# Attention phase: both layer norms' final step moved from Vector to Scalar, one head-sum level moved from Tensor to Vector, stage order rearranged; first row gather waits per group

A Trainium2 kernel in raw Bass, reviewed for correctness before it was run.

## The reference

~~~python
import numpy as np
import jax
import jax.numpy as jnp
def _softmax(x, axis=-1):
    return jax.nn.softmax(x, axis=axis)
def _gelu(x):
    return jax.nn.gelu(x, approximate=True)
def _silu(x):
    return jax.nn.silu(x)
def _sigmoid(x):
    return jax.nn.sigmoid(x)
def _layernorm(x, axis=-1, eps=1e-05):
    m = jnp.mean(x, axis=axis, keepdims=True)
    v = jnp.var(x, axis=axis, keepdims=True)
    return (x - m) / jnp.sqrt(v + eps)
def _scatter_add(tgt, idx, src, axis=0):
    return tgt.at[idx].add(src)
def _segment_sum(src, seg, n):
    return jax.ops.segment_sum(src, seg, n)
kernel_name = 'mk_flamingo_gated_d1_seqx_r4_4b00b1'
def setup_inputs(seed: int=0):
    np.random.seed(seed)
    _w = jnp.asarray
    def _rec_inputs():
        import jax
        import jax.numpy as jnp
        _rk = jax.random.key(seed)
        x = -0.0002928 + 1 * jax.random.normal(jax.random.fold_in(_rk, 1), (8, 256, 512), jnp.float32)
        _lenS = 256 - jax.random.randint(jax.random.fold_in(_rk, 7), (8,), 0, max(1, 256 // 4) + 1, jnp.int32)
        _lenS2 = 256 - jax.random.randint(jax.random.fold_in(_rk, 8), (8,), 0, max(1, 256 // 4) + 1, jnp.int32)
        fside_S2_0 = -0.00337071 + 1.01897 * jax.random.normal(jax.random.fold_in(_rk, 11), (256,), jnp.float32)
        _ctx_2048P = jax.random.normal(jax.random.fold_in(_rk, 12), (8, 16, 512), jnp.float32)
        _ctx_2048c = jax.random.dirichlet(jax.random.fold_in(_rk, 512), 0.3 * jnp.ones((16,), jnp.float32), (8, 256))
        _ctx_2048t = jnp.einsum('bsk,bkd->bsd', _ctx_2048c, _ctx_2048P)
        _ctx_2048t = _ctx_2048t * jax.lax.rsqrt(jnp.mean(jnp.square(_ctx_2048t)) + 1e-12) * 0.953939
        ctx_2048 = 0.000675642 + 1.00031 * (_ctx_2048t + 0.3 * jax.random.normal(jax.random.fold_in(_rk, 612), (8, 256, 512), jnp.float32))
        _g = jax.random.normal(jax.random.fold_in(_rk, 9001), (2, 1), jnp.float32)
        _g = jnp.sign(_g) * jnp.maximum(jnp.abs(_g), 1.0) + (_g == 0) * 1.0
        g_xattn = _g[0]
        g_ffn = _g[1]
        return (x, fside_S2_0, ctx_2048, g_xattn, g_ffn)
    x, fside_S2_0, ctx_2048, g_xattn, g_ffn = _rec_inputs()
    def _L0_xattn_setup():
        import jax, jax.numpy as jnp
        import numpy as np
        key = jax.random.key(seed)
        ks = jax.random.split(key, 5)
        B, D, L, NH = (2, 256, 512, 8)
        H = D // NH
        return {'v': jax.random.normal(ks[0], (B, D, L), jnp.float32), 'k': jax.random.normal(ks[1], (H, L), jnp.float32) * 0.1, 'bias': jax.random.normal(ks[2], (D,), jnp.float32), 'x1': jax.random.normal(ks[3], (B, D, L), jnp.float32), 'x2': jax.random.normal(ks[4], (B, D, L), jnp.float32), 'num_heads': NH}
    _L0_xattn_all = _L0_xattn_setup()
    _L0_xattn_in = {k: v for k, v in _L0_xattn_all.items() if k in ('k',)}
    del _L0_xattn_all
    def _L0_ffn_setup():
        import jax, jax.numpy as jnp
        import numpy as np
        SEQ, BS, H, I, E = (512, 4, 512, 1024, 8)
        key = jax.random.key(seed)
        ks = jax.random.split(key, 5)
        s = 0.02
        return {'hidden_states': jax.random.normal(ks[0], (SEQ, BS, H), dtype=jnp.float32), 'router_w': jax.random.normal(ks[1], (H, E), dtype=jnp.float32) * s, 'gate_w': jax.random.normal(ks[2], (E, H, I), dtype=jnp.float32) * s, 'up_w': jax.random.normal(ks[3], (E, H, I), dtype=jnp.float32) * s, 'down_w': jax.random.normal(ks[4], (E, I, H), dtype=jnp.float32) * s}
    _L0_ffn_all = _L0_ffn_setup()
    _L0_ffn_in = {k: v for k, v in _L0_ffn_all.items() if k in ('router_w', 'gate_w', 'up_w', 'down_w')}
    del _L0_ffn_all
    return {'x': x, 'fside_S2_0': fside_S2_0, 'ctx_2048': ctx_2048, 'g_xattn': g_xattn, 'g_ffn': g_ffn, 'L0_xattn_k': _L0_xattn_in['k'], 'L0_ffn_router_w': _L0_ffn_in['router_w'], 'L0_ffn_gate_w': _L0_ffn_in['gate_w'], 'L0_ffn_up_w': _L0_ffn_in['up_w'], 'L0_ffn_down_w': _L0_ffn_in['down_w']}
def reference(x, fside_S2_0, ctx_2048, g_xattn, g_ffn, L0_xattn_k, L0_ffn_router_w, L0_ffn_gate_w, L0_ffn_up_w, L0_ffn_down_w):
    import jax
    import jax.numpy as jnp
    def _L0_xattn_ref(v, k, bias, x1, x2, num_heads):
        import jax, jax.numpy as jnp
        import numpy as np
        B, D, L = v.shape
        H = D // num_heads
        fft_size = 2 * L
        vr = v.reshape(B, H, num_heads, L)
        x1r = x1.reshape(B, H, num_heads, L)
        x2r = x2.reshape(B, H, num_heads, L)
        kv = vr[:, :, :, None, :] * x2r[:, :, None, :, :]
        k_f = jnp.fft.rfft(k.astype(jnp.float32), n=fft_size)
        y = jnp.fft.irfft(jnp.fft.rfft(kv, n=fft_size) * k_f[None, :, None, None, :], n=fft_size)[..., :L]
        skip = bias.astype(jnp.float32).reshape(H, num_heads)[None, :, :, None, None]
        y = y + kv * skip
        out = jnp.einsum('bhijl,bhil->bhjl', y, x1r)
        return out.reshape(B, D, L)
    def _L0_ffn_ref(hidden_states, router_w, gate_w, up_w, down_w):
        import jax, jax.numpy as jnp
        import numpy as np
        SEQ, BS, H, I, E = (512, 4, 512, 1024, 8)
        router_logits = jnp.einsum('sbh,he->sbe', hidden_states, router_w)
        routing_indices = jnp.argmax(router_logits, axis=-1)
        routing_weights = jax.nn.sigmoid(jnp.max(router_logits, axis=-1))
        out = jnp.zeros_like(hidden_states)
        for e in range(E):
            mask = (routing_indices == e)[..., None]
            g = jnp.einsum('sbh,hi->sbi', hidden_states, gate_w[e])
            u = jnp.einsum('sbh,hi->sbi', hidden_states, up_w[e])
            y = jnp.einsum('sbi,ih->sbh', jax.nn.silu(g) * u, down_w[e])
            out = out + jnp.where(mask, y, jnp.zeros((), out.dtype))
        return out
    x = x + jnp.tanh(g_xattn[0]) * _L0_xattn_ref(_layernorm(x, axis=-1), L0_xattn_k, fside_S2_0, ctx_2048, ctx_2048, 8)
    x = x + jnp.tanh(g_ffn[0]) * _L0_ffn_ref(_layernorm(x, axis=-1), L0_ffn_router_w, L0_ffn_gate_w, L0_ffn_up_w, L0_ffn_down_w)
    return x
_drawn_inputs = setup_inputs
def setup_inputs(seed=0):
    import zlib
    import numpy as np
    out = dict(_drawn_inputs(seed))
    spreads = {}
    factors = {'L0_ffn_router_w': 4.076,
     'L0_ffn_gate_w': 3.901,
     'L0_ffn_up_w': 3.817,
     'L0_ffn_down_w': 3.818}
    for name, (base, spread) in spreads.items():
        noise = np.random.default_rng([zlib.crc32(name.encode()), seed]).standard_normal(out[name].shape)
        drawn = base * np.exp(spread * noise) if base else spread * noise
        out[name] = jnp.asarray(drawn.astype(out[name].dtype))
    for name, factor in factors.items():
        out[name] = (out[name] * factor).astype(out[name].dtype)
    return out
~~~

## The kernel before

This version passed the check below.

Parts that the change does not touch are left out, as marked.

~~~python
import concourse.bass as bass
from concourse import mybir
from contextlib import ExitStack
def flamingo_layer_kernel(
    nc: bass.Bass,
    x_rows: bass.AP,
    ctx_cols: bass.AP,
    skip: bass.AP,
    g_xattn: bass.AP,
    g_ffn: bass.AP,
    k: bass.AP,
    router_w: bass.AP,
    gate_w: bass.AP,
    up_w: bass.AP,
    down_w: bass.AP,
    out: bass.AP,
):
    f32 = mybir.dt.float32
    f32r = mybir.dt.float32r
    i32 = mybir.dt.int32
    ALU = mybir.AluOpType
    ACT = mybir.ActivationFunctionType
    AX = mybir.AxisListType.X
    P = 128
    G, _, L = x_rows.shape
    H = k.shape[0]
    J = 8
    NB = P // (2 * J)
    LB = L // P
    COL = NB * J * J
    E, _, I = gate_w.shape
    IB = I // P
    TILES = G + E - 1
    EPS = 1e-5
    assert 2 * (G - 2) >= TILES + 2
    NOBODY = 2 * G * P
    KPAD = P + L
    CH = 4
    CW = LB * I // CH
    MW = CH * CW
    kpad = nc.dram_tensor("kpad", [H, KPAD], f32)
    strips = nc.dram_tensor("strips", [H, P, L], f32)
    x2_dram = nc.dram_tensor("x2_dram", [G, P, L], f32)
    sorted_x = nc.dram_tensor("sorted_x", [2 * (G - 2) * P, L + 1], f32)
# ... lines 45 to 66 left out
    pos = put("pos", [P, G], i32)
    tile_q = put("tile_q", [1, TILES], i32)
    load_e = put("load_e", [1, E], i32)
    end_q = put("end_q", [1, E], i32)
    mark_pool = put("mark_pool", [P, 3])
    mark_dve = put("mark_dve", [P, 1])
    n_used = put("n_used", [1, 2], i32)
    stats = put("stats", [P, 6])
    mv1 = put("mv1", [P, 2])
    ve1 = put("ve1", [P, 1])
    sd1 = put("sd1", [P, 1])
    rs1 = put("rs1", [P, 1])
    mv2 = put("mv2", [P, 2])
    ve2 = put("ve2", [P, 1])
    sd2 = put("sd2", [P, 1])
    rs2 = put("rs2", [P, 1])
    raw_at = place[0]
    raw = put("raw", [P, CH, CW])
    gate_at = place[0]
    gate = put("gate", [P, 4 * MW], f32r)
    place[0] += 4 * G
    up_at = place[0]
    up = put("up", [P, 4 * MW], f32r)
    down_at = place[0]
    down_hi = put("down_hi", [P, MW], f32r)
    down_lo = put("down_lo", [P, MW], f32r)
    xs = put("xs", [P, L + 1])
    xT_raw = put("xT_raw", [P, LB * P])
    xT_hi = put("xT_hi", [P, LB, P], f32r)
# ... lines 96 to 111 left out
    kv_lo = put("kv_lo", [P, 2, 2, LB * COL], f32r, att)
    prod = put("prod", [P, 2, J + 1, LB * P], f32, att)
    t_raw = put("t_raw", [P, 2, L], f32, att)
    t_hi = put("t_hi", [P, 2, 2, L], f32r, att)
    t_lo = put("t_lo", [P, 2, 2, L], f32r, att)
    x_in = put("x_in", [P, 2, L], f32, att)
    x_res = put("x_res", [P, 2, L], f32, att)
    xn = put("xn", [P, L], f32, att)
    xn2 = put("xn2", [P, L], f32, att)
    xn2T = put("xn2T", [P, LB, P], f32, att)
    vT = put("vT", [P, 2, LB * P], f32, att)
# ... lines 123 to 154 left out
    with ctx:
        def sem(name):
            return ctx.enter_context(nc.semaphore(name))
        psum = [ctx.enter_context(nc.psum_tensor(f"bank{n}", [P, 512], f32)) for n in range(4)]
        pairs = [ctx.enter_context(nc.psum_tensor(f"pair{n}", [P, 1024], f32)) for n in range(2)]
# ... lines 160 to 170 left out
        s_tanh = sem("s_tanh")
        s_x = [sem(f"s_x{n}") for n in range(2)]
        s_c = [sem(f"s_c{n}") for n in range(2)]
        s_cK = [sem(f"s_cK{n}") for n in range(2)]
        s_r = [sem(f"s_r{n}") for n in range(2)]
        s_t = sem("s_t")
        s_x2st = [sem(f"s_x2st{n}") for n in range(2)]
        s_xnc = sem("s_xnc")
        s_wraw = [sem(f"s_wraw{n}") for n in range(CH)]
        s_whi = sem("s_whi")
        s_var1 = sem("s_var1")
        s_sd1 = sem("s_sd1")
        s_xn = sem("s_xn")
        s_vtr = sem("s_vtr")
        s_vT = sem("s_vT")
        s_thi = sem("s_thi")
        s_tlo = sem("s_tlo")
        s_kv = sem("s_kv")
        s_khi = sem("s_khi")
        s_klo = sem("s_klo")
        s_skip = sem("s_skip")
        s_skv = sem("s_skv")
        s_skw = sem("s_skw")
        s_skp = sem("s_skp")
        s_y = sem("s_y")
        s_p = sem("s_p")
        s_add = sem("s_add")
        s_att = sem("s_att")
        s_x2 = sem("s_x2")
        s_var2 = sem("s_var2")
        s_sd2 = sem("s_sd2")
        s_xn2 = sem("s_xn2")
        s_x2tr = sem("s_x2tr")
        s_xn2T = sem("s_xn2T")
        s_log = sem("s_log")
        s_logc = sem("s_logc")
        s_ln1 = sem("s_ln1")
        s_ln2 = sem("s_ln2")
        def wait(eng, s, value):
            if isinstance(value, int) and value <= 0:
                return
            eng.wait_ge(s, value)
        def stages(eng, body):
            body(0, 0, 0)
# ... lines 215 to 235 left out
        GATE, UP, DOWN = range(3)
        def load_matrix(eng, kind, e, before=None, q_before=0):
            for c in range(CH):
                if before is not None:
                    eng.wait_ge(s_ready[before], q_before * CH + (c + 1))
                eng.dma_start(raw_chunk(kind, c), weight_chunk(kind, e, c)).then_inc(s_wraw[c], 16)
        def slot_parts(kind, slot, c):
# ... lines 243 to 247 left out
        with nc.Block() as block:
            @block.sync
            def _(eng):
                def rows(dram, g):
                    return dram[blk(g), :, :].rearrange("o p n -> (o p) n")
                def load_x(g, u, n):
                    wait(eng, s_xn, g - 1)
                    eng.dma_start(x_in[:, u, :], rows(x_rows, g)).then_inc(s_x[u], 16)
                def load_cK(g, u):
                    wait(eng, s_kv, 2 * (g - 1))
# ... lines 258 to 265 left out
                STRIP_PARTS = [range(1), range(1, 2), range(2, G // 2), range(G // 2, G)]
# ... lines 267 to 276 left out
                def store_x2(g, u):
                    eng.wait_ge(s_x2, g + 1)
                    eng.dma_start(rows(x2_dram, g), x_res[:, u, :]).then_inc(s_x2st[u], 16)
                def stage(g, u, n):
                    if known(g, lambda g: g < G - 2):
# ... lines 282 to 287 left out
                    if known(g, lambda g: g >= 2):
                        store_x2(g - 2, u)
                        eng.wait_ge(s_x2st[u], 16 * n)
                        eng.wait_ge(s_xn2, g - 1)
                    eng.dma_start(x_res[:, u, :], rows(x_rows, g)).then_inc(s_r[u], 16)
                    if isinstance(g, int) and g < 2:
                        make_strips(2 + g)
# ... lines 295 to 320 left out
            def _(eng):
# ... lines 322 to 335 left out
                def outer(g, u, n, hh):
# ... lines 337 to 344 left out
                    nc.gpsimd.tensor_tensor(
                        kv[:, hh, :].rearrange("p (a i j) -> p a i j", i=J, j=J),
                        v.unsqueeze(3).broadcast_to([P, LB * NB, J, J]),
                        c.unsqueeze(2).broadcast_to([P, LB * NB, J, J]), ALU.mult).then_inc(s_kv, 1)
                def skip_first(g, u):
                    a = LB * NB
# ... lines 351 to 353 left out
                    nc.gpsimd.tensor_tensor(
                        vc[:, :].rearrange("p (a r) -> p a r", r=2 * J),
                        vT[:, u, :].rearrange("p (a r) -> p a r", r=2 * J),
                        s_g.unsqueeze(1).broadcast_to([P, a, 2 * J]), ALU.mult).then_inc(s_skv, 1)
                    eng.wait_ge(s_skv, g + 1)
                    nc.gpsimd.tensor_tensor(vc[:, :], vc[:, :], cK[:, u, :], ALU.mult).then_inc(s_skip, 1)
                def skip_last(g, u, n):
                    eng.wait_ge(s_skw, g + 1)
                    eng.wait_ge(s_c[u], 16 * (n + 1))
                    wait(eng, s_att, g - 1)
                    nc.gpsimd.tensor_tensor(
                        prod[:, u, J, :].rearrange("p (a h j) -> p a h j", h=2, j=J),
                        cT[:, u, :].rearrange("p (a h j) -> p a h j", h=2, j=J),
                        skip_w[:, :, :].unsqueeze(3).broadcast_to([P, LB * NB, 2, J]), ALU.mult)\
                        .then_inc(s_skp, 1)
                def add_pairs(g, u, hh):
                    eng.wait_ge(s_p, (2 * g + hh + 1) * LB)
                    terms = prod[:, u, 0:J, :].rearrange("p i (a r) -> p i a r", r=2 * J)[:, :, :, hh * J:(hh + 1) * J]
                    nc.gpsimd.tensor_tensor(terms[:, 0:J // 2], terms[:, 0:J // 2], terms[:, J // 2:J], ALU.add)\
                        .then_inc(s_add, 1)
                def before_conv(g, u, n):
                    outer(g, u, n, 0)
# ... lines 376 to 382 left out
                    skip_last(g, u, n)
                    if known(g, lambda g: g < G - 1):
                        before_conv(g + 1, 1 - u, n + u)
                    add_pairs(g, u, 0)
                before_conv(0, 0, 0)
                stages(eng, stage)
                add_pairs(G - 1, 1, 1)
            @block.scalar
            def _(act):
                def root1(g):
                    act.wait_ge(s_var1, g + 1)
                    nc.scalar.activation(sd1[:, :], ve1[:, :], ACT.Sqrt).then_inc(s_sd1, 1)
                def strip_hi(g, u):
                    act.wait_ge(s_t, 16 * (g + 1))
                    wait(act, s_y, (g - 1) * 2 * LB)
                    nc.scalar.activation(t_hi[:, u, :, :], t_raw[:, :, :], ACT.Copy).then_inc(s_thi, 1)
                def v_out(g, u):
                    act.wait_ge(s_vtr, g + 1)
                    wait(act, s_kv, 2 * (g - 1))
                    wait(act, s_skip, g - 1)
                    nc.scalar.activation(vT[:, u, :], v_bank, ACT.Copy).then_inc(s_vT, 1)
                def kv_high(g, u, hh):
                    h = 2 * g + hh
                    act.wait_ge(s_kv, h + 1)
                    wait(act, s_y, (h - 3) * LB)
# ... lines 408 to 412 left out
                def root2(g):
                    act.wait_ge(s_var2, g + 1)
                    nc.scalar.activation(sd2[:, :], ve2[:, :], ACT.Sqrt).then_inc(s_sd2, 1)
                def xn2T_out(g):
                    act.wait_ge(s_x2tr, g + 1)
                    wait(act, s_log, g)
                    nc.scalar.activation(xn2T[:, :, :].rearrange("p b t -> p (b t)"), x2T_bank, ACT.Copy)\
                        .then_inc(s_xn2T, 1)
                def xn2_out(g):
                    act.wait_ge(s_xn2, g + 1)
                    nc.scalar.activation(xn_all[:, blk(g), 0:L].rearrange("p o n -> p (o n)"), xn2[:, :], ACT.Copy)\
                        .then_inc(s_xnc, 1)
                def stage(g, u, n):
                    more = known(g, lambda g: g < G - 1)
                    before = known(g, lambda g: g >= 1)
                    if known(g, lambda g: g < G - 2):
                        root1(g + 2)
                    if more:
                        kv_high(g + 1, 1 - u, 0)
                    if known(g, lambda g: g >= 2):
                        logits_out(g - 2)
                    if before:
                        root2(g - 1)
                    if more:
                        strip_hi(g + 1, 1 - u)
                        kv_high(g + 1, 1 - u, 1)
                    if known(g, lambda g: g < G - 2):
                        v_out(g + 2, u)
                    if before:
                        xn2_out(g - 1)
                        xn2T_out(g - 1)
                root1(0)
                v_out(0, 0)
                root1(1)
                v_out(1, 1)
                strip_hi(0, 0)
                kv_high(0, 0, 0)
                act.wait_ge(s_small, 64)
                nc.scalar.activation(tanh_x[:, :], tanh_x[:, :], ACT.Tanh).then_inc(s_tanh, 1)
                nc.scalar.activation(tanh_f[:, :], tanh_f[:, :], ACT.Tanh).then_inc(s_tanh, 1)
                kv_high(0, 0, 1)
                stages(act, stage)
                logits_out(G - 2)
                root2(G - 1)
                xn2T_out(G - 1)
                logits_out(G - 1)
                xn2_out(G - 1)
            @block.vector
            def _(dve):
                def norm_first(src, mv, ve, done, steps, g):
                    nc.vector.bn_stats(stats[:, :], src).then_inc(steps, 1)
                    dve.wait_ge(steps, 3 * g + 1)
                    nc.vector.tensor_copy(mark_dve[:, :], stats[:, 0:1])
                    nc.vector.bn_aggr(mv[:, :], stats[:, :]).then_inc(steps, 1)
                    dve.wait_ge(steps, 3 * g + 2)
                    nc.vector.tensor_scalar(ve[:, :], mv[:, 1:2], EPS, None, ALU.add).then_inc(done, 1)
                def norm_last(dst, src, mv, sd, rs, s_sd, done, steps, g):
                    dve.wait_ge(s_sd, g + 1)
                    nc.vector.reciprocal(rs[:, :], sd[:, :]).then_inc(steps, 1)
                    dve.wait_ge(steps, 3 * g + 3)
                    nc.vector.tensor_scalar(dst, src, mv[:, 0:1], rs[:, 0:1], ALU.subtract, ALU.mult)\
                        .then_inc(done, 1)
                def ln1(g, u, n):
                    dve.wait_ge(s_x[u], 16 * (n + 1))
                    norm_first(x_in[:, u, :], mv1, ve1, s_var1, s_ln1, g)
                    wait(dve, s_vtr, g)
                    norm_last(xn[:, :], x_in[:, u, :], mv1, sd1, rs1, s_sd1, s_xn, s_ln1, g)
                def strip_lo(g, u):
                    dve.wait_ge(s_thi, g + 1)
                    wait(dve, s_y, (g - 1) * 2 * LB)
                    nc.vector.tensor_tensor(t_lo[:, u, :, :], t_raw[:, :, :], t_hi[:, u, :, :].bitcast(f32),
                                            ALU.subtract).then_inc(s_tlo, 1)
                def kv_low(g, u, hh):
                    h = 2 * g + hh
                    dve.wait_ge(s_khi, h + 1)
                    wait(dve, s_y, (h - 3) * LB)
                    nc.vector.tensor_tensor(kv_lo[:, u, hh, :], kv[:, hh, :], kv_hi[:, u, hh, :].bitcast(f32),
                                            ALU.subtract).then_inc(s_klo, 1)
                def product(g, u, n, hh, lb):
                    h = 2 * g + hh
                    if hh == 0 and lb == 0:
# ... lines 494 to 497 left out
                    c = c[:, :, hh * J:(hh + 1) * J].unsqueeze(3).broadcast_to([P, NB, J, J])
                    dst = prod[:, u, 0:J, lb * P:(lb + 1) * P].rearrange("p i (b r) -> p b i r", r=2 * J)
                    nc.vector.tensor_tensor(dst[:, :, :, hh * J:(hh + 1) * J],
                                            y_bank[lb][:, :].rearrange("p (b i j) -> p b i j", i=J, j=J),
                                            c, ALU.mult).then_inc(s_p, 1)
                def residual(g, u, n):
                    dve.wait_ge(s_att, g + 1)
                    dve.wait_ge(s_r[u], 16 * (n + 1))
                    nc.vector.scalar_tensor_tensor(out=x_res[:, u, :], in0=att_bank, scalar=tanh_x[:, 0:1],
                                                   in1=x_res[:, u, :], op0=ALU.mult, op1=ALU.add)\
                        .then_inc(s_x2, 1)
                def ln2_first(g, u):
                    dve.wait_ge(s_x2, g + 1)
                    norm_first(x_res[:, u, :], mv2, ve2, s_var2, s_ln2, g)
                def ln2_last(g, u):
                    wait(dve, s_x2tr, g)
                    wait(dve, s_xnc, g)
                    norm_last(xn2[:, :], x_res[:, u, :], mv2, sd2, rs2, s_sd2, s_xn2, s_ln2, g)
                def skip_sum(g):
                    dve.wait_ge(s_skip, g + 1)
                    wait(dve, s_skp, g)
                    nc.vector.tensor_reduce(skip_w[:, :, :],
                                            vc[:, :].rearrange("p (a h i) -> p a h i", h=2, i=J), AX, ALU.add)\
                        .then_inc(s_skw, 1)
                def stage(g, u, n):
                    more = known(g, lambda g: g < G - 1)
                    before = known(g, lambda g: g >= 1)
                    product(g, u, n, 0, 0)
                    product(g, u, n, 0, 1)
                    if known(g, lambda g: g < G - 2):
                        ln1(g + 2, u, n + 1)
                    product(g, u, n, 0, 2)
                    if before:
                        residual(g - 1, 1 - u, n - 1 + u)
                        ln2_first(g - 1, 1 - u)
                    product(g, u, n, 0, 3)
                    if before:
                        ln2_last(g - 1, 1 - u)
                    if more:
                        kv_low(g + 1, 1 - u, 0)
                        strip_lo(g + 1, 1 - u)
                    product(g, u, n, 1, 0)
                    product(g, u, n, 1, 1)
                    if more:
                        skip_sum(g + 1)
                    product(g, u, n, 1, 2)
                    product(g, u, n, 1, 3)
                    if more:
                        kv_low(g + 1, 1 - u, 1)
                ln1(0, 0, 0)
                ln1(1, 1, 0)
                strip_lo(0, 0)
                kv_low(0, 0, 0)
                skip_sum(0)
                kv_low(0, 0, 1)
                dve.wait_ge(s_tanh, 2)
                stages(dve, stage)
                residual(G - 1, 1, G // 2 - 1)
                ln2_first(G - 1, 1)
                ln2_last(G - 1, 1)
            @block.tensor
            def _(pe):
                def transposes(bank, src, done):
                    for b in range(LB):
                        last = nc.tensor.transpose(bank[:, b * P:(b + 1) * P], src[:, b * P:(b + 1) * P],
                                                   ident[:, :])
                    last.then_inc(done, 1)
                def v_in(g):
                    pe.wait_ge(s_xn, g + 1)
                    wait(pe, s_vT, g)
                    transposes(v_bank, xn, s_vtr)
                def conv(g, u, hh, blocks):
                    h = 2 * g + hh
                    for lb in blocks:
# ... lines 572 to 580 left out
                                    y_bank[lb][:, :], t[:, u, hh, d * P:(d + 1) * P],
                                    v[:, u, hh, mb * COL:(mb + 1) * COL],
                                    start=(mb == 0 and n == 0), stop=(mb == lb and n == 2))
                        last.then_inc(s_y, 1)
                def logits_of(g):
                    pe.wait_ge(s_xn2T, g + 1)
                    wait(pe, s_logc, g)
                    for b in range(LB):
                        last = nc.tensor.matmul(log_bank, xn2T[:, b, :], router[:, b, :],
                                                start=(b == 0), stop=(b == LB - 1))
                    last.then_inc(s_log, 1)
                def sum_heads(g, u):
                    pe.wait_ge(s_add, 2 * (g + 1))
                    pe.wait_ge(s_skp, g + 1)
                    wait(pe, s_x2, g)
                    terms = [*range(J // 2), J]
                    for lb in range(LB):
                        for i in terms:
                            last = nc.tensor.matmul(att_bank[:, lb * P:(lb + 1) * P],
                                                    prod[:, u, i, lb * P:(lb + 1) * P], ident[:, :],
                                                    start=(i == 0), stop=(i == J), is_transpose=True)
                    last.then_inc(s_att, 1)
                def x2_in(g):
                    pe.wait_ge(s_xn2, g + 1)
                    wait(pe, s_xn2T, g)
                    transposes(x2T_bank, xn2, s_x2tr)
                def stage(g, u, n):
                    before = known(g, lambda g: g >= 1)
                    conv(g, u, 0, (0, 1, 2))
                    if known(g, lambda g: g >= 2):
                        logits_of(g - 2)
                    if before:
                        sum_heads(g - 1, 1 - u)
                    conv(g, u, 0, (3,))
                    conv(g, u, 1, (0, 1, 2))
                    if known(g, lambda g: g < G - 2):
                        v_in(g + 2)
                    if before:
                        x2_in(g - 1)
                    conv(g, u, 1, (3,))
                pe.wait_ge(s_const, 6)
                v_in(0)
                v_in(1)
                stages(pe, stage)
                logits_of(G - 2)
                sum_heads(G - 1, 1)
# ... lines 627 to 632 left out
        s_places = sem("s_places")
        s_sel = sem("s_sel")
        s_sorted = sem("s_sorted")
        s_scat = [sem(f"s_scat{n}") for n in range(G)]
# ... lines 637 to 652 left out
        def routing(dve):
            done = [0]
            def step(instruction):
                done[0] += 1
                instruction.then_inc(s_rt, 1)
                dve.wait_ge(s_rt, done[0])
            V = nc.vector
            ge = [P, G, E]
# ... lines 661 to 663 left out
            step(V.tensor_tensor(hot[:, :, :], cand[:, :, :], e_minus[:, :].unsqueeze(1).broadcast_to(ge),
                                 ALU.mult))
            step(V.tensor_reduce(pick[:, :], hot[:, :, :], AX, ALU.min))
            V.tensor_tensor(hot[:, :, :], e_minus[:, :].unsqueeze(1).broadcast_to(ge),
                            pick[:, :].unsqueeze(2).broadcast_to(ge), ALU.is_equal).then_inc(s_hot, 1)
            dve.wait_ge(s_cnt, 1)
            step(V.tensor_copy(total[:, :, :], psum[1][:, 0:G * E].rearrange("p (g e) -> p g e", e=E)))
            src, dst = total, scan_a
            shift = 1
            while shift < G:
                V.tensor_copy(dst[:, 0:shift, :], src[:, 0:shift, :])
                step(V.tensor_tensor(dst[:, shift:G, :], src[:, shift:G, :], src[:, 0:G - shift, :], ALU.add))
                src, dst = dst, (scan_b if dst is scan_a else scan_a)
                shift *= 2
            counts = src[:, G - 1, :]
            step(V.tensor_tensor(over[:, :, :], counts.unsqueeze(2).broadcast_to([P, E, G]),
                                 bounds[:, :].unsqueeze(1).broadcast_to([P, E, G]), ALU.is_gt))
            step(V.tensor_reduce(n_tiles[:, :], over[:, :, :], AX, ALU.add))
            step(V.tensor_scalar(n_tiles[:, 0:1], n_tiles[:, 0:1], 1.0, None, ALU.max))
            def sums(steps):
                for n, shift in enumerate((1, 2, 4)):
                    V.tensor_copy(steps[n + 1][:, 0:shift], steps[n][:, 0:shift])
                    step(V.tensor_tensor(steps[n + 1][:, shift:E], steps[n][:, shift:E],
                                         steps[n][:, 0:E - shift], ALU.add))
                return steps[3]
            end_e = sums([n_tiles, *ends])
            step(V.tensor_tensor(base_e[:, :], end_e[:, :], n_tiles[:, :], ALU.subtract))
            step(V.tensor_scalar(base_e[:, :], base_e[:, :], float(P), None, ALU.mult))
            step(V.tensor_tensor(dst[:, :, :], src[:, :, :], total[:, :, :], ALU.subtract))
            step(V.tensor_tensor(dst[:, :, :], psum[0][:, 0:G * E].rearrange("p (g e) -> p g e", e=E),
                                 dst[:, :, :], ALU.add))
            step(V.tensor_tensor(dst[:, :, :], dst[:, :, :], base_e[:, :].unsqueeze(1).broadcast_to(ge), ALU.add))
            step(V.tensor_tensor(dst[:, :, :], dst[:, :, :], hot[:, :, :], ALU.mult))
            step(V.tensor_reduce(pos_f[:, :], dst[:, :, :], AX, ALU.add))
            V.tensor_copy(pos[:, :], pos_f[:, :]).then_inc(s_pos, 1)
            dve.wait_ge(s_places, 1)
            for g in range(G):
                V.tensor_scalar(select[:, g, :], places[:, :], pos_f[:, g:g + 1], None, ALU.is_equal).then_inc(s_sel, 1)
            def low_parts(kind):
                for c in range(CH):
                    hi, lo = slot_parts(kind, 0, c)
                    dve.wait_ge(s_whi, kind * CH + c + 1)
                    V.tensor_tensor(lo, raw[:, c, :], hi.bitcast(f32), ALU.subtract).then_inc(s_ready[kind], 1)
            low_parts(GATE)
            step(V.tensor_scalar(used[:, :], n_tiles[:, :], 0.0, None, ALU.is_gt))
            rank_e = sums([used, *ranks])
            ee = [P, E, E]
            step(V.tensor_scalar(last_q[:, :], iota_e[:, :], rank_e[:, E - 1:E], -1.0, ALU.subtract, ALU.is_ge))
            step(V.tensor_scalar(last_q[:, :], last_q[:, :], end_e[:, E - 1:E], None, ALU.mult))
            step(V.tensor_scalar(rank_e[:, :], rank_e[:, :], -1.0, None, ALU.add))
            step(V.tensor_tensor(match[:, :, :], rank_e[:, :].unsqueeze(1).broadcast_to(ee),
                                 iota_e[:, :].unsqueeze(2).broadcast_to(ee), ALU.is_equal))
            step(V.tensor_tensor(match[:, :, :], match[:, :, :], used[:, :].unsqueeze(1).broadcast_to(ee),
                                 ALU.mult))
            step(V.tensor_tensor(match2[:, :, :], match[:, :, :], iota_e[:, :].unsqueeze(1).broadcast_to(ee),
                                 ALU.mult))
            step(V.tensor_reduce(sel_e[:, :], match2[:, :, :], AX, ALU.add))
            step(V.tensor_tensor(match2[:, :, :], match[:, :, :], end_e[:, :].unsqueeze(1).broadcast_to(ee),
                                 ALU.mult))
            step(V.tensor_reduce(sel_end[:, :], match2[:, :, :], AX, ALU.add))
            step(V.tensor_tensor(sel_end[:, :], sel_end[:, :], last_q[:, :], ALU.max))
            te = [P, TILES, E]
            step(V.tensor_tensor(past[:, :, :], iota_t[:, :].unsqueeze(2).broadcast_to(te),
                                 sel_end[:, :].unsqueeze(1).broadcast_to(te), ALU.is_ge))
            step(V.tensor_reduce(tq_f[:, :], past[:, :, :], AX, ALU.add))
            V.tensor_copy(load_e[:, :], sel_e[0:1, :])
            V.tensor_copy(end_q[:, :], sel_end[0:1, :])
# ... lines 731 to 771 left out
        FIRST = 5
# ... lines 773 to 783 left out
        with nc.Block() as block:
            @block.sync
            def _(eng):
# ... lines 787 to 792 left out
                load_matrix(eng, UP, second_e, GATE, 1)
                def load_three(q, before, q_before):
                    ahead = expert(q + 2)
                    load_matrix(eng, GATE, ahead, before, q_before)
# ... lines 797 to 803 left out
            def _(dve):
                def split_matrix(kind, slot, count):
                    for c in range(CH):
                        hi, lo = slot_parts(kind, slot, c)
                        dve.wait_ge(s_wraw[c], (count + 1) * 16)
                        nc.vector.tensor_copy(hi, raw[:, c, :]).then_inc(s_whi, 1)
                        dve.wait_ge(s_whi, count * CH + (c + 1))
                        nc.vector.tensor_tensor(lo, raw[:, c, :], hi.bitcast(f32), ALU.subtract)\
# ... lines 812 to 876 left out
            def _(eng):
                one = ones[:, 0:1]
                def after(place, *waits):
                    for s, value in waits:
                        wait(eng, s, value)
                    nc.gpsimd.tensor_tensor(mark_pool[:, place:place + 1], one, one, ALU.mult)
                def low_x(t):
                    eng.wait_ge(s_xT, t + 1)
                    nc.gpsimd.tensor_tensor(flat(xT_lo), xT_raw[:, :], flat(xT_hi).bitcast(f32), ALU.subtract)\
                        .then_inc(s_xlo, 1)
                    keep_numbers(t)
                def keep_numbers(t):
                    wait(eng, s_held, t)
                    nc.gpsimd.tensor_tensor(id_next[:, :], xs[:, L:L + 1], one, ALU.mult).then_inc(s_next, 1)
                def out_rows(t):
                    eng.wait_ge(s_ys, t + 1)
                    eng.wait_ge(s_x2s, 16 * (t + 1))
                    nc.gpsimd.tensor_tensor(ys[:, :], ys[:, :], x2s[:, :], ALU.add).then_inc(s_add, 1)
                    after(0, (s_add, t + 1))
                    nc.gpsimd.indirect_dma_start(
                        out=out.rearrange("g p n -> (g p) n"),
                        out_offset=bass.IndirectOffsetOnAxis(ap=id_rows[:, 0:1], axis=0),
                        in_=ys[:, :], in_offset=None, bounds_check=G * P - 1, oob_is_err=False).then_inc(s_out, 16)
                def tile(t):
                    eng.wait_ge(s_next, t + 1)
                    nc.gpsimd.tensor_tensor(id_held[:, :], id_next[:, :], one, ALU.mult).then_inc(s_held, 1)
                    eng.wait_ge(s_silu, t + 1)
                    eng.wait_ge(s_upc, t + 1)
                    nc.gpsimd.tensor_tensor(hid[:, :], hid[:, :], mid[:, :], ALU.mult).then_inc(s_hid, 1)
                    low_x(t + 1)
                    if known(t, lambda t: t > 0):
                        out_rows(t - 1)
                    eng.wait_ge(s_hT, t + 1)
                    nc.gpsimd.tensor_tensor(flat(hT_lo), mid[:, :], flat(hT_hi).bitcast(f32), ALU.subtract)\
                        .then_inc(s_hlo, 1)
                    after(1, (s_held, t + 1), (s_out, 16 * t))
# ... lines 913 to 927 left out
            def _(pe):
                def expert_of(t):
                    return pe.value_load(tile_q[0:1, blk(t)], min_val=0, max_val=E - 1)
                def x_in_array(t):
# ... lines 932 to 936 left out
                    last.then_inc(s_xtr, 1)
                def project(bank, weights, slot, done):
                    for half in range(I // 512):
                        for b in range(LB):
                            hi = slot * (2 * MW) + (b * I + half * 512)
                            lo = slot * (2 * MW) + (MW + b * I + half * 512)
                            for n, (a, o) in enumerate(((xT_hi, hi), (xT_hi, lo), (xT_lo, hi))):
                                last = nc.tensor.matmul(bank[:, half * 512:(half + 1) * 512], a[:, b, :],
                                                        weights[:, bass.ds(o, 512)],
                                                        start=(b == 0 and n == 0), stop=(b == LB - 1 and n == 2))
                    last.then_inc(done, 1)
                def down(t):
                    q = expert_of(t)
# ... lines 950 to 966 left out
                    pe.wait_ge(s_ready[UP], (q + 1) * CH)
                    project(up_bank, up, slot, s_up)
                    x_in_array(t + 1)
                    if known(t, lambda t: t > 0):
                        down(t - 1)
                    pe.wait_ge(s_hid, t + 1)
                    wait(pe, s_hT, t)
                    for b in range(IB):
                        last = nc.tensor.transpose(h_bank[b // LB][:, (b % LB) * P:(b % LB + 1) * P],
                                                   hid[:, b * P:(b + 1) * P], ident[:, :])
                    last.then_inc(s_htr, 1)
                routing_counts(pe)
                pe.wait_ge(s_sel, G)
                for b in range(LB):
                    for g in range(G):
                        last = nc.tensor.matmul(x_bank[:, b * P:(b + 1) * P], xn_all[:, g, b * P:(b + 1) * P],
                                                select[:, g, :], start=(g == 0), stop=(g == G - 1))
                last.then_inc(s_xtr, 1)
                last_tile = tiles(pe, tile)
                down(last_tile)
_NAMES = {
    "x_rows": "x", "ctx_cols": "ctx_2048", "skip": "fside_S2_0", "g_xattn": "g_xattn", "g_ffn": "g_ffn",
    "k": "L0_xattn_k", "router_w": "L0_ffn_router_w", "gate_w": "L0_ffn_gate_w", "up_w": "L0_ffn_up_w",
    "down_w": "L0_ffn_down_w",
}
def kernel(**inputs):
    import numpy as np
    import concourse.bacc as bacc
    from concourse import mybir as mb
    from concourse.bass_utils import run_bass_kernel_spmd
    nb, d, length = inputs["x"].shape
    groups = d // 16
    def by_group(a):
        a = np.asarray(a).reshape(nb, groups, 16, length).transpose(1, 0, 2, 3)
        return a.reshape(groups, nb * 16, length)
    arrays = {n: np.asarray(inputs[m]) for n, m in _NAMES.items()}
    arrays["x_rows"] = by_group(inputs["x"])
    cols = by_group(inputs["ctx_2048"]).reshape(groups, nb * 16, length // 128, 128)
    arrays["ctx_cols"] = cols.transpose(0, 3, 2, 1).reshape(groups, 128, length // 128 * nb * 16)
    nc = bacc.Bacc("TRN2", target_bir_lowering=False, num_devices=1)
    args = []
    for name, a in arrays.items():
        arrays[name] = a = np.ascontiguousarray(a)
        args.append(nc.dram_tensor(name, a.shape, mb.dt.from_np(a.dtype), kind="ExternalInput").ap())
    args.append(nc.dram_tensor("out", arrays["x_rows"].shape, mb.dt.float32, kind="ExternalOutput").ap())
    flamingo_layer_kernel(nc, *args)
    got = run_bass_kernel_spmd(nc, [arrays], core_ids=[0]).results[0]["out"]
    return got.reshape(groups, nb, 16, length).transpose(1, 0, 2, 3).reshape(nb, d, length)
~~~

## The change

The change rebalances the engines in the attention phase. Vector now produces only `rs` and `nb = -mean * rs`, and Scalar applies each layer norm as one `Identity` activation with per-partition scale and bias. Vector adds another level of the head sum in `add_fours`, so Tensor accumulates three terms per block instead of five. The stage bodies are reordered so that the new cross-engine waits overlap other work, and the first gather of sorted rows starts as each `select` slice becomes ready.

~~~diff
--- before.py
+++ after.py
@@ -75,12 +75,14 @@
     mv1 = put("mv1", [P, 2])
     ve1 = put("ve1", [P, 1])
     sd1 = put("sd1", [P, 1])
     rs1 = put("rs1", [P, 1])
+    nb1 = put("nb1", [P, 1])
     mv2 = put("mv2", [P, 2])
     ve2 = put("ve2", [P, 1])
     sd2 = put("sd2", [P, 1])
     rs2 = put("rs2", [P, 1])
+    nb2 = put("nb2", [P, 1])
     raw_at = place[0]
     raw = put("raw", [P, CH, CW])
     gate_at = place[0]
     gate = put("gate", [P, 4 * MW], f32r)
@@ -179,8 +181,9 @@
         s_wraw = [sem(f"s_wraw{n}") for n in range(CH)]
         s_whi = sem("s_whi")
         s_var1 = sem("s_var1")
         s_sd1 = sem("s_sd1")
+        s_nb1 = sem("s_nb1")
         s_xn = sem("s_xn")
         s_vtr = sem("s_vtr")
         s_vT = sem("s_vT")
         s_thi = sem("s_thi")
@@ -194,12 +197,14 @@
         s_skp = sem("s_skp")
         s_y = sem("s_y")
         s_p = sem("s_p")
         s_add = sem("s_add")
+        s_add2 = sem("s_add2")
         s_att = sem("s_att")
         s_x2 = sem("s_x2")
         s_var2 = sem("s_var2")
         s_sd2 = sem("s_sd2")
+        s_nb2 = sem("s_nb2")
         s_xn2 = sem("s_xn2")
         s_x2tr = sem("s_x2tr")
         s_xn2T = sem("s_xn2T")
         s_log = sem("s_log")
@@ -391,8 +396,19 @@
             def _(act):
                 def root1(g):
                     act.wait_ge(s_var1, g + 1)
                     nc.scalar.activation(sd1[:, :], ve1[:, :], ACT.Sqrt).then_inc(s_sd1, 1)
+                def norm(dst, src, rs, nb, done):
+                    nc.scalar.activation(dst, src, ACT.Identity, bias=nb[:, 0:1], scale=rs[:, 0:1]).then_inc(done, 1)
+                def norm1(g, u):
+                    act.wait_ge(s_nb1, g + 1)
+                    wait(act, s_vtr, g)
+                    norm(xn[:, :], x_in[:, u, :], rs1, nb1, s_xn)
+                def norm2(g, u):
+                    act.wait_ge(s_nb2, g + 1)
+                    wait(act, s_x2tr, g)
+                    wait(act, s_xnc, g)
+                    norm(xn2[:, :], x_res[:, u, :], rs2, nb2, s_xn2)
                 def strip_hi(g, u):
                     act.wait_ge(s_t, 16 * (g + 1))
                     wait(act, s_y, (g - 1) * 2 * LB)
                     nc.scalar.activation(t_hi[:, u, :, :], t_raw[:, :, :], ACT.Copy).then_inc(s_thi, 1)
@@ -426,25 +442,30 @@
                     more = known(g, lambda g: g < G - 1)
                     before = known(g, lambda g: g >= 1)
                     if known(g, lambda g: g < G - 2):
                         root1(g + 2)
+                        norm1(g + 2, u)
                     if more:
                         kv_high(g + 1, 1 - u, 0)
                     if known(g, lambda g: g >= 2):
                         logits_out(g - 2)
+                    if more:
+                        strip_hi(g + 1, 1 - u)
                     if before:
                         root2(g - 1)
+                        norm2(g - 1, 1 - u)
                     if more:
-                        strip_hi(g + 1, 1 - u)
                         kv_high(g + 1, 1 - u, 1)
                     if known(g, lambda g: g < G - 2):
                         v_out(g + 2, u)
                     if before:
                         xn2_out(g - 1)
                         xn2T_out(g - 1)
                 root1(0)
+                norm1(0, 0)
                 v_out(0, 0)
                 root1(1)
+                norm1(1, 1)
                 v_out(1, 1)
                 strip_hi(0, 0)
                 kv_high(0, 0, 0)
                 act.wait_ge(s_small, 64)
@@ -453,8 +474,9 @@
                 kv_high(0, 0, 1)
                 stages(act, stage)
                 logits_out(G - 2)
                 root2(G - 1)
+                norm2(G - 1, 1)
                 xn2T_out(G - 1)
                 logits_out(G - 1)
                 xn2_out(G - 1)
             @block.vector
@@ -465,19 +487,19 @@
                     nc.vector.tensor_copy(mark_dve[:, :], stats[:, 0:1])
                     nc.vector.bn_aggr(mv[:, :], stats[:, :]).then_inc(steps, 1)
                     dve.wait_ge(steps, 3 * g + 2)
                     nc.vector.tensor_scalar(ve[:, :], mv[:, 1:2], EPS, None, ALU.add).then_inc(done, 1)
-                def norm_last(dst, src, mv, sd, rs, s_sd, done, steps, g):
+                def norm_last(mv, sd, rs, nb, s_sd, s_norm, done, steps, g):
                     dve.wait_ge(s_sd, g + 1)
+                    wait(dve, s_norm, g)
                     nc.vector.reciprocal(rs[:, :], sd[:, :]).then_inc(steps, 1)
                     dve.wait_ge(steps, 3 * g + 3)
-                    nc.vector.tensor_scalar(dst, src, mv[:, 0:1], rs[:, 0:1], ALU.subtract, ALU.mult)\
+                    nc.vector.tensor_scalar(nb[:, :], mv[:, 0:1], rs[:, 0:1], -1.0, ALU.mult, ALU.mult)\
                         .then_inc(done, 1)
                 def ln1(g, u, n):
                     dve.wait_ge(s_x[u], 16 * (n + 1))
                     norm_first(x_in[:, u, :], mv1, ve1, s_var1, s_ln1, g)
-                    wait(dve, s_vtr, g)
-                    norm_last(xn[:, :], x_in[:, u, :], mv1, sd1, rs1, s_sd1, s_xn, s_ln1, g)
+                    norm_last(mv1, sd1, rs1, nb1, s_sd1, s_xn, s_nb1, s_ln1, g)
                 def strip_lo(g, u):
                     dve.wait_ge(s_thi, g + 1)
                     wait(dve, s_y, (g - 1) * 2 * LB)
                     nc.vector.tensor_tensor(t_lo[:, u, :, :], t_raw[:, :, :], t_hi[:, u, :, :].bitcast(f32),
@@ -508,12 +530,14 @@
                         .then_inc(s_x2, 1)
                 def ln2_first(g, u):
                     dve.wait_ge(s_x2, g + 1)
                     norm_first(x_res[:, u, :], mv2, ve2, s_var2, s_ln2, g)
-                def ln2_last(g, u):
-                    wait(dve, s_x2tr, g)
-                    wait(dve, s_xnc, g)
-                    norm_last(xn2[:, :], x_res[:, u, :], mv2, sd2, rs2, s_sd2, s_xn2, s_ln2, g)
+                def ln2_last(g):
+                    norm_last(mv2, sd2, rs2, nb2, s_sd2, s_xn2, s_nb2, s_ln2, g)
+                def add_fours(g, u):
+                    dve.wait_ge(s_add, 2 * (g + 1))
+                    nc.vector.tensor_tensor(prod[:, u, 0:2, :], prod[:, u, 0:2, :], prod[:, u, 2:4, :], ALU.add)\
+                        .then_inc(s_add2, 1)
                 def skip_sum(g):
                     dve.wait_ge(s_skip, g + 1)
                     wait(dve, s_skp, g)
                     nc.vector.tensor_reduce(skip_w[:, :, :],
@@ -525,17 +549,20 @@
                     product(g, u, n, 0, 0)
                     product(g, u, n, 0, 1)
                     if known(g, lambda g: g < G - 2):
                         ln1(g + 2, u, n + 1)
+                    if before:
+                        add_fours(g - 1, 1 - u)
                     product(g, u, n, 0, 2)
+                    product(g, u, n, 0, 3)
                     if before:
                         residual(g - 1, 1 - u, n - 1 + u)
                         ln2_first(g - 1, 1 - u)
-                    product(g, u, n, 0, 3)
-                    if before:
-                        ln2_last(g - 1, 1 - u)
                     if more:
                         kv_low(g + 1, 1 - u, 0)
+                    if before:
+                        ln2_last(g - 1)
+                    if more:
                         strip_lo(g + 1, 1 - u)
                     product(g, u, n, 1, 0)
                     product(g, u, n, 1, 1)
                     if more:
@@ -551,11 +578,12 @@
                 skip_sum(0)
                 kv_low(0, 0, 1)
                 dve.wait_ge(s_tanh, 2)
                 stages(dve, stage)
+                add_fours(G - 1, 1)
                 residual(G - 1, 1, G // 2 - 1)
                 ln2_first(G - 1, 1)
-                ln2_last(G - 1, 1)
+                ln2_last(G - 1)
             @block.tensor
             def _(pe):
                 def transposes(bank, src, done):
                     for b in range(LB):
@@ -589,12 +617,12 @@
                         last = nc.tensor.matmul(log_bank, xn2T[:, b, :], router[:, b, :],
                                                 start=(b == 0), stop=(b == LB - 1))
                     last.then_inc(s_log, 1)
                 def sum_heads(g, u):
-                    pe.wait_ge(s_add, 2 * (g + 1))
+                    pe.wait_ge(s_add2, g + 1)
                     pe.wait_ge(s_skp, g + 1)
                     wait(pe, s_x2, g)
-                    terms = [*range(J // 2), J]
+                    terms = [0, 1, J]
                     for lb in range(LB):
                         for i in terms:
                             last = nc.tensor.matmul(att_bank[:, lb * P:(lb + 1) * P],
                                                     prod[:, u, i, lb * P:(lb + 1) * P], ident[:, :],
@@ -608,11 +636,11 @@
                     before = known(g, lambda g: g >= 1)
                     conv(g, u, 0, (0, 1, 2))
                     if known(g, lambda g: g >= 2):
                         logits_of(g - 2)
+                    conv(g, u, 0, (3,))
                     if before:
                         sum_heads(g - 1, 1 - u)
-                    conv(g, u, 0, (3,))
                     conv(g, u, 1, (0, 1, 2))
                     if known(g, lambda g: g < G - 2):
                         v_in(g + 2)
                     if before:
@@ -975,11 +1003,12 @@
                         last = nc.tensor.transpose(h_bank[b // LB][:, (b % LB) * P:(b % LB + 1) * P],
                                                    hid[:, b * P:(b + 1) * P], ident[:, :])
                     last.then_inc(s_htr, 1)
                 routing_counts(pe)
-                pe.wait_ge(s_sel, G)
                 for b in range(LB):
                     for g in range(G):
+                        if b == 0:
+                            pe.wait_ge(s_sel, g + 1)
                         last = nc.tensor.matmul(x_bank[:, b * P:(b + 1) * P], xn_all[:, g, b * P:(b + 1) * P],
                                                 select[:, g, :], start=(g == 0), stop=(g == G - 1))
                 last.then_inc(s_xtr, 1)
                 last_tile = tiles(pe, tile)
~~~

## The check

The check is the build for the chip, then a run in the instruction-level simulator with its race detector on. The run must end, and the outputs must be finite and agree with the reference within bounds. The ways it can end:

A. it passes
B. a data race: two accesses to the same memory (SBUF, PSUM or DRAM) that nothing orders, a PSUM bank conflict among them
C. a semaphore race: a wait that different increments can meet, or an increment or clear that is not ordered with a wait and can change what the wait sees
D. deadlock or hang: instructions wait on each other for ever, whether the build finds the cycle, the simulator stops, or the run times out
E. NaN or inf turns up in an output or on the way
F. wrong values: finite, but they differ from the reference by more than the check allows
G. a read of memory that was never written or still holds another tile's data, or an access out of bounds
H. the build refuses the kernel: no space, an operand or instruction that the hardware rules do not allow, or a check of the builder such as low-precision accumulation
I. the chip stops the program with an error

## The review, before the run

**Deadlock.** This is the largest risk, because the in-order streams of three engines changed.

- Vector stage g runs `ln1(g + 2)`, which needs Scalar's `root1(g + 2)`, the first item of Scalar stage g. Its `wait(dve, s_norm, g)` then needs `norm1(g + 1)`, from Scalar stage g-1.
- `norm1(g + 2)` waits for `s_vtr >= g + 2`, which is `v_in(g + 1)` in Tensor stage g-1.
- `add_fours(g - 1)` waits for `s_add >= 2g`. The last of those increments is `add_pairs(g - 1, hh=1)`, which needs only products from Vector stage g-1. It must precede the visible `skip_last(g)` in the Pool stage.
- `sum_heads(g - 1)` now follows `conv(g, u, 0, (3,))`. That convolution needs only bank 3, released by the previous head's product. `residual` moved behind `product(g, u, n, 0, 3)` to match.
- Scalar runs `strip_hi(g + 1)` before `root2(g - 1)`. It needs all convolutions of g-1 and the strip DMA for g+1.
- `norm2(g - 1)` needs `ln2_last(g - 1)`, which needs `root2(g - 1)` just before it and `kv_low(g + 1, 0)`. That in turn needs `kv_high(g + 1, 0)`, earlier in Scalar's stream.
- Prologue: `root1(0)`, `norm1(0)`, `v_out(0)`, `root1(1)`, `norm1(1)` match `ln1(0)`, `ln1(1)`, `v_in(0)`, `v_in(1)`.
- Tail: `add_fours(G - 1, 1)` follows Pool's final `add_pairs`, and `sum_heads(G - 1, 1)` waits for `s_add2 >= 16`.

**The doubtful place.** The issue of the strip DMA is not shown. A cycle would need strip g+1 to be issued after Sync's wait for `s_xn2 >= g`. That would put it in Sync stage g+1, behind the `x_res` reload. The old Vector order already needed `strip_lo(g + 1)` before `product(g, u, n, 1, 0)`, so such a late load would have stalled every stage. `make_strips(2 + g)` in stages 0 and 1 also suggests that strips are prepared ahead. A cycle is unlikely.

**Races on the norm buffers.**

- `rs1` and `nb1` are rewritten only after `s_xn >= g`, when Scalar has finished norm g-1. Scalar reads them after `s_nb1 >= g + 1`. The second pair is the same with `s_xn2` and `s_nb2`.
- `x_in` is reloaded after `s_xn >= g - 1`, now raised by its last reader. `bn_stats` precedes that reader through `s_nb1`.
- `x_res` is reloaded after the store completes and after `s_xn2 >= g - 1`.
- `xn` is protected by `s_vtr`. `xn2` is protected by `s_x2tr` and `s_xnc`, both now waited for on Scalar.
- `ve` and `sd` keep their old handshake.
- `s_ln1` and `s_ln2` still rise by three per group: `bn_stats`, `bn_aggr`, `reciprocal`.

**Races on `prod`.** Pool's in-place halves complete before `s_add` reaches 2(g+1). Vector folds rows 2:4 into 0:2 and raises `s_add2`. Tensor reads rows 0, 1 and J after `s_add2` and `s_skp`. Reuse of the slot after `s_att` remains valid, since `s_att` now follows `s_add2`. `start=(i == 0)` and `stop=(i == J)` still fit `[0, 1, J]`.

**Row gather.** `s_sel` is raised once per group by one in-order engine, and the first block waits for `g + 1`. Blocks 1 to 3 follow the wait for 16. Vector's PSUM reads in routing precede the first `s_sel`, so the earlier start does not meet them.

**Semaphores.** `s_xn` and `s_xn2` change owner entirely to Scalar. Each new semaphore has one incrementing engine, so no wait mixes sources.

**Build.** `tensor_scalar` with a pointer and an immediate already occurs in the routing code. `Identity` with `[P, 1]` scale and bias is an ordinary activation (Trainium skill, "ScalarE: Activation LUTs"). The two new tiles add 64 bytes per partition and keep 4-byte alignment. The hidden layout is tight, and a later `s_add` could in principle be named "s_add2" too; both are small risks.

**Numerics.** `x * rs - mean * rs` differs from `(x - mean) * rs` by rounding only, because the means are small against the deviations. The reassociated head sum is also fp32. A flipped argmax is very unlikely.

Least trust: Scalar's new `strip_hi` before `root2` order, against the unseen strip loads.

A 0.86, B 0.03, C 0.01, D 0.04, E 0.005, F 0.025, G 0.01, H 0.015, I 0.005.

Forecast: A.

## The result

The version passed the check.

## Why

The version passed with the race detector on. The printed lines account for this as follows, with G = 16.

**The norm's new hand-off.** Vector writes `rs` and `nb`, and Scalar reads them after `act.wait_ge(s_nb1, g + 1)` or the `s_nb2` twin. The `reciprocal` on `rs` carries its own `steps` increment, which Vector waits for before it issues the instruction that raises `s_nb1`.

Reuse is closed by `wait(dve, s_norm, g)`. The printed Scalar order gives the same fact a second time. `root1(g + 2)` follows the previous stage's `v_out(g + 1)`, which waits for `s_vtr >= g + 2`. That in turn needs `v_in(g + 1)` and hence `s_xn >= g + 2`. The second norm has such a chain through `xn2T_out`.

**Source rows.** Scalar never waits for the load of `x_in` itself. It inherits that order, because Vector waits on `s_x[u]`, then runs `bn_stats`, and raises `s_nb1` last. The reload waits for `s_xn >= g - 1`, which is now raised by the activation that read the slot. For `x_res` the reload waits for the store and for `eng.wait_ge(s_xn2, g - 1)`. Had `s_xn` stayed on Vector's `nb` instruction, the reload could have overwritten rows that Scalar was still reading.

**The head sum.** `add_pairs` folds rows 4 to 7 into 0 to 3 for each head, and `add_fours` folds rows 2 and 3 into 0 and 1. `terms = [0, 1, J]` therefore counts every product once, plus the skip row. The old list would have counted rows 2 and 3 twice.

`pe.wait_ge(s_add2, g + 1)` keeps Tensor behind the in-place add. A wait still on `s_add` would have raced with it. `add_fours` runs 15 times in the stages and once in the tail, which reaches the 16 that `sum_heads(G - 1, 1)` needs.

**Deadlock.** In Vector's stage, `add_fours(g - 1)` stands before `residual(g - 1)`. In Tensor's stage, `conv(g, u, 0, (3,))` stands before `sum_heads(g - 1)`, which waits for that `add_fours`. `residual` then waits for `s_att` from `sum_heads`, so the chain runs forward. With `add_fours` behind `residual` in Vector, `residual` would wait for Tensor and Tensor for an instruction Vector had not reached.

In Scalar, `root1` and `norm1` open the stage. `kv_high(g + 1, 1 - u, 0)` stands before `norm2`, so Vector's `kv_low`, now ahead of `ln2_last`, has its input.

**`strip_hi` before `root2`.** This is safe only if the strip DMA is not issued behind Sync's wait for `s_xn2 >= g`. The issue line is left out. The completed run shows that no cycle arose, but not which line prevents it.

**Row gather.** Each increment of `s_sel` stands for one slice. At `b == 0` Tensor waits for `g + 1`, and later blocks follow the wait for 16. Waiting for `g` would have let Tensor read each slice before the increment that stands for it.

**Numbers.** `x * rs - mean * rs` equals the old form up to rounding, and the reassociated sum stays fp32. The check passed on its inputs. The pass says nothing about inputs whose mean is large against their deviation.

The evidence does not settle how much margin the tolerance leaves, or whether the version is faster.

## On a chip

The pass gives no chip timing: by the Trainium skill's "SBUF — State Buffer" page, a Vector instruction with two SBUF inputs contends with Pool instructions that read SBUF, and `add_fours` adds such an instruction beside Pool's work. The head sum also still rests on fp32 `is_transpose=True` matmuls accumulating in PSUM, as it did before the change, and nothing shown is a chip run of that.

## The review in hindsight

The forecast was right. The deciding step was following each in-order stream across stages: `add_fours(g - 1)` needs Pool's two `add_pairs` of that group, whose products come from the previous Vector stage, `sum_heads` follows it, and `residual` follows both. The review also placed `add_pairs(g - 1, hh=1)` correctly, in the Pool lines before `skip_last(g)`, from the calls that remain visible.

One argument was weaker than its wording. On the strip loads it says that a late load "would have stalled every stage". A stall is not a failure, so the earlier pass does not rule out that placement: in the old Vector order `ln2_last(g - 1)` stood before `strip_lo(g + 1)`, and a late load could merely have been slow. The review did state exactly what a cycle would require, called this the place of least trust, and kept 4 % for a deadlock, which is fair for lines that are left out.

It could have closed the buffer reuse more firmly by noting that `v_out` and `xn2T_out` in Scalar's own stream already imply the guards on `rs`, `nb` and `xn`, and the `s_x2tr` guard on `xn2`; they do not imply the `s_xnc` one.

## What to carry to other kernels

When the last step of a computation moves to another engine, check that the semaphore guarding reuse of its inputs moves with the new last reader, and that every buffer once written and read by a single engine now has a wait between the engines. When a reduction level moves, check that the list of remaining terms, the wait in front of them and the tail call change together. Then follow each engine's stream across stage boundaries and confirm that the instruction that meets each wait can be reached without anything that stands behind that wait.
